# Perceiver layer: masked cross-attention, causal self-attention and quantised feed-forward network

A Trainium2 kernel in raw Bass, and a series of changes to it. Each change is traced through the code, then its result is given.

A first pass walks 14 blocks of 896 context rows: the scalar and GpSimd engines (for block 0 the scalar and vector engines) split each block into a high and a low part, and the tensor engine projects keys into `ps_k` and values into `ps_v` and scores query groups for a row maximum. The scalar engine evacuates both projections, the vector engine derives the low key part with `low_keys` and takes maxima, and the sync engine stores the results in DRAM scratch. A second pass reloads keys into `k_stack`, where three of every four partitions hold high or low copies, and reloads values into `v_in`; halves stored without a low part are separated by `split_stack`. Self-attention and the feed-forward part follow. Each engine has its own program, and explicit counting semaphores such as `hi_ready`, `lo_ready`, `stack_split` and `q_spread` order them.

## The inputs

The reference program's inputs, by name, type and shape:

~~~text
x: float32 [1, 128, 256]
ctx_1024: float32 [1, 12544, 256]
mask_BxSxS2_bf0: bool [1, 128, 12544]
L0_xattn_Wq: float32 [256, 256]
L0_xattn_bq: float32 [256]
L0_xattn_Wk: float32 [256, 256]
L0_xattn_bk: float32 [256]
L0_xattn_Wv: float32 [256, 256]
L0_xattn_bv: float32 [256]
L0_attn_Wqvk: float32 [256, 768]
L0_attn_Wo: float32 [256, 256]
L0_ffn_w_gate: float32 [768, 256]
L0_ffn_w_up: float32 [768, 256]
L0_ffn_w_down: float32 [256, 768]
~~~

## The kernel

This version passes the check below. Parts that the changes do not touch are left out, as marked.

~~~python
import concourse.bass as bass
from concourse import mybir
from contextlib import ExitStack
H = 16
HD = 16
D = H * HD
Q = 128
SK = 12544
F = 768
P = 128
DC = D // P
KT = SK // P
T = 7
NB = KT // T
BK = T * P
HK = BK // 2
HT = H // DC
PR = H // 2
SLOTS = 3
STRIDE = SLOTS + 1
SR = 96
VW = HD + 1
TILE_ROWS = P // 4
PAIR_ROWS = P // 2
MAX_ROWS = (32, 96)
NG = H // 2
PIECES = 4
UP = (4, 4, 6)
NU = len(UP)
ORDER = [(t, a) for m in range(DC) for t in range(T) for a in range(m * PR // DC, (m + 1) * PR // DC)]
GROUPS = [ORDER[g + sum(UP[:w]):g + sum(UP[:w + 1])] for g in range(0, T * PR, sum(UP)) for w in range(NU)]
UNITS = len(GROUPS)
HU = UNITS // DC
SLOTS_P = 2 * NU
WHOLE = 1
RAW = PR // 2
V_TILES = [range(t, min(t + 2, T)) for t in range(0, T, 2)]
NV = len(V_TILES)
PROJECTIONS = (("k", 0, 0), None, ("v", 0), None, ("k", 0, 1), None, ("v", 1), None,
               ("k", 1, 0), None, ("v", 2), None, ("k", 1, 1), None, ("v", 3), None)
ROOT_GUESS = 1597463007.0
LEAST = -3.0e38
MAGIC = 12582912.0
TILE_PARTS = (slice(0, 1), slice(1, 3), slice(3, 6))
EPS = 1e-5
BIG = -float(2 ** 60)
BLOCK = 32
FT = F // P
FH = F // 2
LAG = NG // 2
PREPARE_SLOT = 9
WARM_FIRST = 9
WARM_OPEN = 2
WARM_FOLD = 23
WARM_PASS = 5
WARM_SELF = (0, 0, 0, 1)
WARM = (14, 10, 7, 8, 9, 13, 6, 2)
def perceiver_layer(nc: bass.Bass, x_d, ctx_d, maskn_d, maskt_d, wqn_d, wqr_d, bqn_d, bqr_d, wk_d, bk_d, wv_d, bv_d,
                    wqvk_d, wo_d, wgate_d, wup_d, wdown_d, eye_d, headmask_d, pairmask_d, causal_d, out_d):
    f32, f32r, bf16 = mybir.dt.float32, mybir.dt.float32r, mybir.dt.bfloat16
    i32, u8 = mybir.dt.int32, mybir.dt.uint8
    ALU, ACT, AX = mybir.AluOpType, mybir.ActivationFunctionType, mybir.AxisListType
    k_hi_d = nc.dram_tensor("k_hi_scratch", [NB, DC, P, BK], f32, kind="Internal").ap()
    k_lo_d = nc.dram_tensor("k_lo_scratch", [NB, DC, P, BK], f32, kind="Internal").ap()
    v_d = nc.dram_tensor("v_scratch", [NB, P, T * H * VW], f32, kind="Internal").ap()
    with ExitStack() as stack_of_contexts:
        enter = stack_of_contexts.enter_context
        def sb(name, shape, dt=f32):
            return enter(nc.sbuf_tensor(name, shape, dt))
        def sem(name):
            return enter(nc.semaphore(name))
# ... lines 72 to 77 left out
        WN = 3 * DC * F
# ... lines 79 to 136 left out
        ps_a = enter(nc.psum_tensor("ps_a", [P, 7, 512], f32))
        ps_k = enter(nc.psum_tensor("ps_k", [P, 512], f32))
        ps_v = ps_a[:, 6, :]
        UNIT_BANK = [sum(UP[:n]) // 2 for n in range(NU)]
# ... lines 141 to 210 left out
        def first_piece(tile, n):
            c, half = n % 2, slice(n // 2 * HK, (n // 2 + 1) * HK)
            return tile[:, c, half]
        def group_heads(u):
            m, e, n = u // 4, u // 2 % 2, u % 2
            rows = ((2, 3), (0, 1)) if n == 0 else ((0, 1), (2, 3))
            return [[(j, m * HT + 2 * j + e) for j in part] for part in rows]
        def copied_rows(u):
            return running[:, 2 * (u ^ 1):2 * (u ^ 1) + 2, :]
        def pair_scores(u, w):
            bank = w * (2 + 2 * (u % 2))
            return ps_a[:, bank:bank + 2, 0:HK]
        def cell(u, k, ab):
            if UP[u % NU] == 4:
                return ab, k
            if ab == 0:
                return (1, k) if k < 2 else (0, k - 2)
            return (2, k) if k < 4 else (1, k - 2)
        def max_rows(ab, part):
            row, a = MAX_ROWS[ab], part * PR // 2
            return (q_stack[row:row + 1, a:a + PR // 2, ab, :],
                    ps_a[row:row + 1, 3 + 2 * part:5 + 2 * part, :].rearrange("p n (a b q) -> p (n a) b q", a=2, b=2)[:, :, ab, :])
        def split_first(s, m):
            return m == 0 or isinstance(s, int) and s < WHOLE
        def low_keys_done(s, m, n):
            if isinstance(s, int) and s < WHOLE:
                return (s * DC + m) * 2 + n + 1
            return s * 2 + WHOLE * 2 + n + 1
        def scored_in(slot):
            u = slot // 2
            return (1, u + LAG) if u < LAG else (0, u - LAG)
        block = enter(nc.Block())
        @block.sync
        def _(sp):
# ... lines 245 to 261 left out
            for slot in range(1, STRIDE):
                sp.dma_start(row_mask[slot::STRIDE, 0:2], pairmask_d[0:2 * HD, :]).then_inc(rows_in, 16)
            sp.dma_start(row_mask[SLOTS::STRIDE, 2:4], pairmask_d[0:2 * HD, :]).then_inc(rows_in, 16)
            sp.dma_start(ctx_bufs[1], ctx_d[1]).then_inc(ctx_in[1], 16)
            sp.dma_start(bv[:], bv_d).then_inc(bv_in, 16)
            sp.dma_start(wqvk[:], wqvk_d).then_inc(attn_w_in, 16)
            sp.dma_start(wo[:], wo_d).then_inc(attn_w_in, 16)
            def load(s, par):
                sp.wait_ge(ctx_split, (s - 1) * PIECES)
                sp.dma_start(ctx_bufs[par], ctx_d[s]).then_inc(ctx_in[par], 16)
            def store_keys(s, par, m):
                sp.wait_ge(hi_ready, (s * DC + m + 1) * 2)
                sp.dma_start(k_hi_d[s, m], k_hi[:, par, m, :].bitcast(f32)).then_inc(hi_stored[par][m], 16)
                if split_first(s, m):
                    sp.wait_ge(lo_ready, low_keys_done(s, m, 1))
                    sp.dma_start(k_lo_d[s, m], k_lo[:, m, :].bitcast(f32)).then_inc(lo_stored[m], 16)
            def store_values(s, par):
                sp.wait_ge(v_evacuated, s * NV + NV)
                sp.dma_start(v_d[s], v_new[:, par].rearrange("p t h w -> p (t h w)")).then_inc(v_stored[par], 16)
            def move(s, par):
                load(s + 2, par)
                store_keys(s, par, 0)
                store_keys(s, par, 1)
                store_values(s, par)
            for s in range(2):
                move(s, s)
            with sp.Fori(2, NB // 2) as i:
                for par in range(2):
                    move(i * 2 - 2 + par, par)
            def load_keys(b, par, m):
                for slot in range(1, STRIDE):
                    src = (k_lo_d if slot == 2 and split_first(b, m) else k_hi_d)[b, m]
                    sp.dma_start(k_stack[slot::STRIDE, par, m * PR // 2:(m + 1) * PR // 2, :].bitcast(f32),
                                 src.rearrange("(p r) k -> r p k", r=2 * HD)).then_inc(stack_in[par][m], 16)
            def load_values(b, par):
                sp.dma_start(v_in[:, par * T * H * VW:(par + 1) * T * H * VW], v_d[b]).then_inc(v_back[par], 16)
            def wait_keys_stored(b):
                for m in range(DC):
                    sp.wait_ge(hi_stored[b][m], 16)
                    if split_first(b, m):
                        sp.wait_ge(lo_stored[m], 16 * (b + 1))
            wait_keys_stored(0)
            for m in range(DC):
                load_keys(0, 0, m)
            for par in range(2):
                for m in range(DC):
                    store_keys(NB - 2 + par, par, m)
                store_values(NB - 2 + par, par)
            sp.wait_ge(w_split, 2)
            sp.wait_ge(q_spread, 8)
            sp.wait_ge(v_stored[0], 16)
            load_values(0, 0)
            wait_keys_stored(1)
# ... lines 315 to 319 left out
            for m in range(DC):
                for par in range(2):
                    sp.wait_ge(hi_stored[par][m], 16 * NB // 2)
                sp.wait_ge(lo_stored[m], 16 * (WHOLE if m else NB))
            for par in range(2):
                sp.wait_ge(v_stored[par], 16 * NB // 2)
# ... lines 326 to 340 left out
        def _(pool):
# ... lines 342 to 346 left out
            for n, (fill, value) in enumerate(fills[:-2]):
                nc.gpsimd.memset(fill, value).then_inc(consts_set, 1)
                pool.wait_ge(consts_set, n + 1)
            def split_context(s, par, first):
                for n in range(PIECES):
                    pool.wait_ge(ctx_hi_ready, s * PIECES + n + 1)
                    if not first:
                        pool.wait_ge(run_taken, (s - 2) * NG + LAG + 2 * n)
                    c, half = n // 2, slice(n % 2 * HK, (n % 2 + 1) * HK)
                    nc.gpsimd.tensor_tensor(ctx_lo[:, par, c, half], ctx_bufs[par][:, c * BK:(c + 1) * BK][:, half],
                                            ctx_hi[:, par, c, half].bitcast(f32), ALU.subtract).then_inc(ctx_split, 1)
            def load_rows(s, par, first):
                if not first:
                    pool.wait_ge(mask_in[par], (s - par) * 8)
                    pool.wait_ge(max_scored, (s - 1) * NG)
                pool.dma_start(mask_b[:, par, :], maskn_d[s].bitcast(u8)).then_inc(mask_in[par], 16)
            def spread_queries(ab):
                nc.gpsimd.tensor_scalar(q_stack[:, :, ab, :], qr, row_mask[:, ab:ab + 1], 1.0, ALU.mult,
                                        ALU.mult).then_inc(q_spread, 1)
                nc.gpsimd.tensor_scalar(qh, qr, row_mask[:, 2 + ab:3 + ab], 1.0, ALU.mult, ALU.mult).then_inc(q_spread, 1)
                pool.wait_ge(q_spread, 4 * ab + 1)
                nc.gpsimd.tensor_scalar(q_stack[:, :, ab, :], q_stack[:, :, ab, :].bitcast(f32), row_mask[:, 4:5], 1.0,
                                        ALU.mult, ALU.mult).then_inc(q_spread, 1)
                pool.wait_ge(q_spread, 4 * ab + 3)
                nc.gpsimd.tensor_tensor(q_stack[:, :, ab, :], q_stack[:, :, ab, :].bitcast(f32), qh,
                                        ALU.add).then_inc(q_spread, 1)
                pool.wait_ge(q_spread, 4 * ab + 4)
            pool.wait_ge(mask_all_in[1], 16)
            load_rows(0, 0, True)
            load_rows(1, 1, True)
            pool.wait_ge(ctx_split, PIECES)
            split_context(1, 1, True)
            pool.wait_ge(q_copied, 1)
            pool.wait_ge(rows_ready, 1)
            spread_queries(0)
            spread_queries(1)
            split_context(2, 0, False)
            load_rows(2, 0, False)
            for n, (fill, value) in enumerate(fills[-2:]):
                nc.gpsimd.memset(fill, value).then_inc(consts_set, 1)
                pool.wait_ge(consts_set, len(fills) - 1 + n)
            split_context(3, 1, False)
            load_rows(3, 1, False)
            with pool.Fori(2, NB // 2) as i:
                split_context(i * 2, 0, False)
                load_rows(i * 2, 0, False)
                split_context(i * 2 + 1, 1, False)
                load_rows(i * 2 + 1, 1, False)
            pool.wait_ge(v_projected, NB * NV)
            pool.wait_ge(ctx_split, NB * PIECES)
            nc.gpsimd.memset(k_stack[:, 1, :, :].bitcast(f32), 1.0).then_inc(consts_set, 1)
            pool.wait_ge(max_scored, NB * NG)
            for b in range(2):
                pool.wait_ge(mask_in[b], NB * 8)
                pool.dma_start(mask_b[:, b, :], maskt_d[b].bitcast(u8)).then_inc(mask_t_in[b], 16)
            with pool.Fori(1, NB // 2) as i:
                for par in range(2):
                    b = i * 2 + par
                    pool.wait_ge(mask_t_in[par], i * 16)
                    pool.wait_ge(scored, (b - 1) * UNITS)
                    pool.dma_start(mask_b[:, par, :], maskt_d[b].bitcast(u8)).then_inc(mask_t_in[par], 16)
        @block.scalar
        def _(act):
            def high_piece(s, par, n):
                c, half = n // 2, slice(n % 2 * HK, (n % 2 + 1) * HK)
                act.wait_ge(ctx_in[par], s * 8 + par * 8)
                nc.scalar.copy(ctx_hi[:, par, c, half], ctx_bufs[par][:, c * BK:(c + 1) * BK][:, half]).then_inc(ctx_hi_ready, 1)
            def root(nth):
                act.wait_ge(variance_ready, nth)
                nc.scalar.activation(small[:, 2:3], stats[:, 9:10], ACT.Sqrt, bias=magic[:, 2:3]).then_inc(root_ready, 1)
            def high_weights(part, arrived):
                act.wait_ge(arrived, 16)
                nc.scalar.copy(w_hi[:, part].rearrange("p c n -> p (c n)"),
                               w_kv[:, part * DC * D:(part + 1) * DC * D]).then_inc(w_high, 1)
            act.wait_ge(consts_set, 6)
            nc.scalar.activation(stats[:, 20:21], magic[:, 0:1], ACT.Sqrt)
# ... lines 423 to 427 left out
            high_weights(0, wk_in)
            for n in range(PIECES):
                act.wait_ge(first_in[n // 2], 16)
                nc.scalar.copy(first_piece(ctx_hi[:, 0], n), first_piece(ctx_bufs[0].rearrange("p (c k) -> p c k", c=DC), n)
                               ).then_inc(ctx_hi_ready, 1)
            high_weights(1, wv_in)
            act.wait_ge(bk_in, 16)
            def evacuate_keys(s, par, m, n, first):
                act.wait_ge(k_projected, (s * DC + m) * 2 + n + 1)
                if not first and n == 0:
                    act.wait_ge(hi_stored[par][m], (s - par) * 8)
                keys = k_hi[:, par, m, n * HK:(n + 1) * HK]
                nc.scalar.activation(keys if split_first(s, m) else keys.bitcast(f32), ps_k[:, 0:HK], ACT.Identity,
                                     bias=bk[:, m:m + 1]).then_inc(hi_ready, 1)
            def evacuate_values(s, par, k):
                act.wait_ge(v_projected, s * NV + k + 1)
                tiles = V_TILES[k]
                nc.scalar.copy(v_new[:, par, tiles[0]:tiles[-1] + 1, :, 0:HD],
                               ps_v[:, 0:len(tiles) * D].rearrange("p (t h d) -> p t h d", t=len(tiles), h=H)
                               ).then_inc(v_evacuated, 1)
            def copy_scores(s, u):
                act.wait_ge(max_scored, s * NG + u + 1)
                if isinstance(s, int) and s == 0:
                    nc.scalar.copy(copied_rows(u), pair_scores(u, 0)).then_inc(run_taken, 1)
                else:
                    act.wait_ge(run_taken, s * NG + u - 1)
                    nc.scalar.copy(staged[:, u % 2], pair_scores(u, 0)).then_inc(max_copied, 1)
            def evacuate(s, par, first=False, ahead=2):
# ... lines 456 to 458 left out
                for slot, work in enumerate(PROJECTIONS):
# ... lines 460 to 463 left out
                        continue
                    if work[0] == "v":
                        evacuate_values(s, par, work[1])
                        if first and work[1] == 0:
                            nc.scalar.mul(big_eye[:], eye[:], BIG).then_inc(eyes_set, 1)
                            nc.scalar.copy(eye_b[:], eye[:]).then_inc(eyes_set, 1)
                        if first and work[1] == 1:
                            high_piece(1, 1, 0)
                            high_piece(1, 1, 1)
                            act.wait_ge(q_projected, 2)
                            nc.scalar.copy(qr.rearrange("p a q -> p (a q)"),
                                           ps_a[:, 4:6, :].rearrange("p a n -> p (a n)")).then_inc(q_copied, 1)
                            high_piece(1, 1, 2)
                            high_piece(1, 1, 3)
                    else:
                        evacuate_keys(s, par, work[1], work[2], isinstance(s, int) and s < 2)
                        if first and slot == 0:
                            act.wait_ge(bq_in, 16)
                            nc.scalar.mul(bqs[:], bqn[:], HD ** -0.5).then_inc(bias_ready, 1)
                            act.wait_ge(bias_ready, 1)
                            act.wait_ge(q_projected, 1)
                            for m in range(DC):
                                nc.scalar.activation(x3[:, m * Q:(m + 1) * Q], ps_a[:, 1, m * Q:(m + 1) * Q], ACT.Identity,
                                                     bias=bqs[:, m:m + 1], scale=HD ** -0.5).then_inc(x3_ready, 1)
                    of_last, u = scored_in(slot)
                    if not (of_last and first):
                        copy_scores(s - of_last, u)
                    if not first and ahead > 0 and slot in (2, 6, 10):
                        if slot == 2:
                            act.wait_ge(v_projected, s * NV)
                        high_piece(s + 1, 1 - par, slot // 4 + 1)
                    if ahead > 1 and slot == 14:
                        act.wait_ge(v_projected, s * NV + 3)
                        high_piece(s + 2, par, 0)
            evacuate(0, 0, first=True)
            evacuate(1, 1)
            with act.Fori(1, NB // 2 - 1) as i:
                evacuate(i * 2, 0)
                evacuate(i * 2 + 1, 1)
            evacuate(NB - 2, 0, ahead=1)
            evacuate(NB - 1, 1, ahead=0)
            for u in range(LAG, NG):
                copy_scores(NB - 1, u)
            act.wait_ge(q_spread, 8)
            for part in range(2):
                act.wait_ge(max_rows_ready, 2 * part + 2)
                nc.scalar.mul(*max_rows(0, part), 1.0).then_inc(first_rows_set, 1)
            for par in range(2):
                act.wait_ge(v_stored[par], 16 * NB // 2)
# ... lines 513 to 524 left out
            act.wait_ge(k2_projected, 1)
            nc.scalar.copy(k2_t.rearrange("p m k -> p (m k)"), ps_v[:, 0:D]).then_inc(k2_copied, 1)
            act.wait_ge(v2_projected, 1)
            nc.scalar.copy(v2_sb[:, :, 0:HD], ps_a[:, 5, 0:D].rearrange("p (h d) -> p h d", h=H)).then_inc(v2_copied, 1)
# ... lines 529 to 535 left out
            act.wait_ge(transposed, 3)
            nc.scalar.copy(xt[:, :, :].rearrange("p c q -> p (c q)"), ps_k[:, 0:D]).then_inc(transposed_copied, 1)
            act.wait_ge(gate_scale_ready, 1)
            nc.scalar.activation(gate_q[:, FH:F], ps_a[:, 3, 0:FH], ACT.Identity, bias=magic[:, 0:1],
# ... lines 540 to 547 left out
            act.wait_ge(up_clipped, 1)
            nc.scalar.activation(up_q, up_q, ACT.Identity, bias=magic[:, 1:2]).then_inc(up_unshifted, 1)
            act.wait_ge(up_unshifted, 1)
            act.wait_ge(both_scales_ready, 1)
# ... lines 552 to 561 left out
        def _(dve):
            steps = [0]
            def link(instruction):
                steps[0] += 1
                instruction.then_inc(dve_steps, 1)
                dve.wait_ge(dve_steps, steps[0])
# ... lines 568 to 577 left out
            def copy_turned(nth, psum):
                dve.wait_ge(transposed, nth)
                nc.vector.tensor_copy(xt[:, :, :].rearrange("p c q -> p (c q)"), psum).then_inc(transposed_copied, 1)
            nc.vector.memset(row_mask[:], 0.0).then_inc(row_mask_clear, 1)
            dve.wait_ge(x_in, 16)
            layernorm_by_root(1, x0[:]).then_inc(normed, 1)
            copy_turned(1, ps_a[:, 0, 0:D])
            def low_piece(n):
                dve.wait_ge(ctx_hi_ready, n + 1)
                nc.vector.tensor_tensor(first_piece(ctx_lo[:, 0], n), first_piece(ctx_bufs[0].rearrange("p (c k) -> p c k", c=DC), n),
                                        first_piece(ctx_hi[:, 0], n).bitcast(f32), ALU.subtract).then_inc(ctx_split, 1)
            def low_weights(part):
                dve.wait_ge(w_high, part + 1)
                nc.vector.tensor_tensor(w_lo[:, part].rearrange("p c n -> p (c n)"), w_kv[:, part * DC * D:(part + 1) * DC * D],
                                        w_hi[:, part].rearrange("p c n -> p (c n)").bitcast(f32),
                                        ALU.subtract).then_inc(w_split, 1)
# ... lines 594 to 598 left out
            def low_keys(s, par, m, n):
                half = slice(n * HK, (n + 1) * HK)
                dve.wait_ge(hi_ready, (s * DC + m) * 2 + n + 1)
                if n == 0 and not (isinstance(s, int) and s == 0):
                    dve.wait_ge(lo_stored[m], s * 16)
                nc.vector.scalar_tensor_tensor(k_lo[:, m, half], ps_k[:, 0:HK], bk[:, m:m + 1],
                                               k_hi[:, par, m, half].bitcast(f32), ALU.add,
                                               ALU.subtract).then_inc(lo_ready, 1)
# ... lines 607 to 612 left out
            nc.vector.tensor_tensor(q_pair[:, :, :, :].rearrange("p e m q -> p e (m q)"),
                                    x3[:, :].unsqueeze(1).to_broadcast([P, 2, D]),
                                    parity_mask[:, :].unsqueeze(2).to_broadcast([P, 2, D]), ALU.mult).then_inc(q_ready, 1)
            nc.vector.memset(row_max, LEAST).then_inc(row_max_ready, 1)
            def ask_flag(n):
                dve.wait_ge(mask_all_in[n], 16)
                nc.vector.tensor_reduce(flag_f[:, n:n + 1], mask_all[:, n * SK // 8:(n + 1) * SK // 8], AX.X,
                                        ALU.max).then_inc(flag_asked, 1)
# ... lines 621 to 625 left out
            link(nc.vector.tensor_scalar(row_mask[:, 5:6], row_mask[:, 5:6], -2.0, None, ALU.mult))
            nc.vector.tensor_tensor(row_mask[:, 4:5], row_mask[:, 4:5], row_mask[:, 5:6], ALU.add).then_inc(rows_ready, 1)
            dve.wait_ge(flag_summed, 1)
            nc.vector.tensor_scalar(flag_i[0:1, 0:1], ps_a[0:1, 3, 0:1], 0.0, None, ALU.is_gt).then_inc(flag_ready, 1)
            def maximum(s, par, u):
                known = isinstance(s, int)
                dve.wait_ge(max_scored, s * NG + u + 1)
                nc.vector.tensor_reduce(block_max[:, 2 * u:2 * u + 2, par], pair_scores(u, 1), AX.X, ALU.max).then_inc(max_taken, 1)
                if not (known and s == 0):
                    if u % LAG == 0:
                        dve.wait_ge(run_taken, (s - 1) * NG + LAG + u)
                    dve.wait_ge(max_copied, (s - 1) * NG + u + 1)
                    nc.vector.tensor_tensor(copied_rows(u), copied_rows(u), staged[:, u % 2], ALU.max).then_inc(run_taken, 1)
            def fold_block_maxima(s, par):
                dve.wait_ge(max_taken, s * NG + NG)
                dve.wait_ge(row_max_ready, s + 1)
                nc.vector.tensor_tensor(row_max, row_max, block_max[:, :, par], ALU.max).then_inc(row_max_ready, 1)
            def step(s, par, slots=range(0, H, 2)):
                for slot in slots:
                    work = PROJECTIONS[slot]
                    if work[0] == "k" and split_first(s, work[1]):
                        low_keys(s, par, work[1], work[2])
                    of_last, u = scored_in(slot)
                    maximum(s - of_last, (1 - par) if of_last else par, u)
                    if u == NG - 1:
                        fold_block_maxima(s - 1, 1 - par)
# ... lines 652 to 667 left out
            nc.vector.tensor_reduce(neg_max[:], block_max[:, :, :], AX.X, ALU.max,
                                    negate=True).then_inc(row_max_ready, 1)
            dve.wait_ge(q_spread, 8)
            for part in range(2):
                dve.wait_ge(max_rows_ready, 2 * part + 2)
                nc.vector.tensor_scalar(*max_rows(1, part), 1.0, None, ALU.mult).then_inc(second_rows_set, 1)
            link(nc.vector.tensor_reduce(slot_is[:], eye[:, :].rearrange("p (r s) -> p s r", s=STRIDE), AX.X, ALU.add))
            link(nc.vector.tensor_scalar(hi_sign[:], slot_is[:, 2:3], -2.0, 1.0, ALU.mult, ALU.add))
# ... lines 676 to 678 left out
            def arrived(b):
                dve.wait_ge(stack_in[b % 2][1], b // 2 * 48 + 48)
            def round_row(b, n):
                done = (b - WHOLE) * RAW + n
                if done >= len(signed):
                    dve.wait_ge(stack_split, WHOLE * RAW + done - len(signed) + 1)
                nc.vector.tensor_scalar(signed[done % len(signed)], k_stack[:, b % 2, PR - RAW + n, :].bitcast(f32),
                                        hi_sign[:], slot_is[:, 0:1], ALU.mult, ALU.add).then_inc(rounded, 1)
            def split_stack(b):
                arrived(b)
                round_row(b, 0)
                for n in range(RAW):
                    if n + 1 < RAW:
                        round_row(b, n + 1)
                    done = (b - WHOLE) * RAW + n
                    dve.wait_ge(rounded, done + 1)
                    row = k_stack[:, b % 2, PR - RAW + n, :]
                    nc.vector.scalar_tensor_tensor(row, row.bitcast(f32), slot_is[:, 2:3], signed[done % len(signed)].bitcast(f32),
                                                   ALU.mult, ALU.add).then_inc(stack_split, 1)
            for b in range(WHOLE):
                arrived(b)
                nc.vector.memset(peak[:, b:b + 1], 0.0).then_inc(stack_split, RAW)
            for b in range(WHOLE, 2):
                split_stack(b)
            dve.wait_ge(ffn_w_in, 48)
            scale_b = w_scale[:, :].unsqueeze(2).to_broadcast([P, WN // BLOCK, BLOCK])
            rec_b = w_rec[:, :].unsqueeze(2).to_broadcast([P, WN // BLOCK, BLOCK])
            link(nc.vector.tensor_reduce(w_scale[:], w_blocks, AX.X, ALU.max, apply_absolute_value=True))
            link(nc.vector.tensor_scalar(w_scale[:], w_scale[:], 1.0 / 7.0, 1e-12, ALU.mult, ALU.max))
            link(nc.vector.reciprocal(w_rec[:], w_scale[:]))
            link(nc.vector.tensor_tensor(w_blocks, w_blocks, rec_b, ALU.mult))
            split_stack(2)
            link(nc.vector.tensor_scalar(w_raw, w_raw, MAGIC, MAGIC, ALU.add, ALU.subtract))
            link(nc.vector.tensor_scalar(w_raw, w_raw, 7.0, -8.0, ALU.min, ALU.max))
            split_stack(3)
            link(nc.vector.tensor_tensor(w_blocks, w_blocks, scale_b, ALU.mult))
# ... lines 715 to 736 left out
            nc.vector.tensor_tensor(q2_split.rearrange("p e m q -> p e (m q)"),
                                    ps_a[:, 4, 0:D].unsqueeze(1).to_broadcast([P, 2, D]),
                                    parity_mask[:, :].unsqueeze(2).to_broadcast([P, 2, D]), ALU.mult).then_inc(q2_copied, 1)
            for j in range(4):
                dve.wait_ge(self_scored, 1)
# ... lines 742 to 756 left out
            dve.wait_ge(wv_turned, 1)
            nc.vector.tensor_copy(xt[:, :, :].rearrange("p c q -> p (c q)"), ps_k[:, 0:D]).then_inc(wv_copied, 1)
            dve.wait_ge(wo_done, 1)
            link(nc.vector.tensor_tensor(x2[:], ps_x[:, 0:D], x1[:], ALU.add))
            def ask_peak(views):
                for n, view in enumerate(views):
                    last = nc.vector.tensor_reduce(peak[:, n:n + 1], view, AX.X, ALU.max, apply_absolute_value=True)
                last.then_inc(peak_ready, 1)
            def scales(nth, count, at):
                dve.wait_ge(peak_spread, nth)
                link(nc.vector.tensor_reduce(small[:, at:at + 1], ps_x[:, 0:count * P], AX.X, ALU.max))
                link(nc.vector.tensor_scalar(small[:, at:at + 1], small[:, at:at + 1], 1.0 / 32767.0, 1e-12,
                                             ALU.mult, ALU.max))
                return nc.vector.reciprocal(small[:, at + 1:at + 2], small[:, at:at + 1])
            def shift_up(dst, src, at):
                return nc.vector.tensor_scalar(dst, src, small[:, at + 1:at + 2], MAGIC, ALU.mult, ALU.add)
            def limit(dst):
                return nc.vector.tensor_scalar(dst, dst, MAGIC + 32767.0, MAGIC - 32768.0, ALU.min, ALU.max)
# ... lines 775 to 781 left out
            link(limit(turned_rows))
            nc.vector.tensor_scalar(turned_rows, turned_rows, MAGIC, small[:, 8:9], ALU.subtract, ALU.mult).then_inc(rows_rounded, 1)
            up_ps, gate_ps = ps_a[:, 0:2, 0:FH], ps_a[:, 2:4, 0:FH]
            for n in range(2):
# ... lines 786 to 792 left out
            link(limit(gate_q))
            nc.vector.tensor_scalar(gate_q, gate_q, MAGIC, small[:, 8:9], ALU.subtract, ALU.mult).then_inc(gate_ready, 1)
            dve.wait_ge(ffn_projected, 4)
            ask_peak([up_ps[:, n, :] for n in range(2)])
# ... lines 797 to 814 left out
            for n, part in enumerate(TILE_PARTS):
# ... lines 816 to 823 left out
                link(nc.vector.tensor_scalar(columns, columns, MAGIC + 32767.0, MAGIC, ALU.min, ALU.subtract))
                nc.vector.tensor_tensor(columns, columns, gate_sign[:, at], ALU.mult).then_inc(part_ready, 1)
            dve.wait_ge(down_done, 1)
            nc.vector.scalar_tensor_tensor(x3[:], ps_k[:, 0:D], small[:, 8:9], x2[:], ALU.mult, ALU.add).then_inc(result_ready, 1)
        @block.tensor
        def _(pe):
            part_pairs = ((w_hi, ctx_hi), (w_hi, ctx_lo), (w_lo, ctx_hi))
            terms = [(w, part, c) for w, part in part_pairs for c in range(DC)]
            def project_keys(s, par, m, n):
                very_first = isinstance(s, int) and s == 0 and m == 0 and n == 0
                if not very_first:
# ... lines 835 to 838 left out
                    if split_first(last_s, last_m):
                        pe.wait_ge(lo_ready, low_keys_done(last_s, last_m, last_n))
                    else:
                        pe.wait_ge(hi_ready, (s * DC + m) * 2 + n)
                for k, (w, part, c) in enumerate(terms):
                    if very_first:
                        pe.wait_ge((ctx_hi_ready, ctx_split, w_split)[k // DC], c + 1 if k < 2 * DC else 1)
                    last = nc.tensor.matmul(ps_k[:, 0:HK], w[:, 0, c, m * P:(m + 1) * P],
                                            part[:, par, c, n * HK:(n + 1) * HK], start=(k == 0), stop=(k == len(terms) - 1))
                last.then_inc(k_projected, 1)
            def project_values(s, par, k):
# ... lines 850 to 855 left out
                last.then_inc(v_projected, 1)
            def project(s, par, slot):
                work = PROJECTIONS[slot]
                if work is None:
                    return
                if work[0] == "k":
                    project_keys(s, par, *work[1:])
                else:
                    project_values(s, par, work[1])
            def score_for_max(s, par, u, masked):
                m, n = u // 4, u % 2
                if u % LAG == 0:
                    pe.wait_ge(hi_ready, (s * DC + m + 1) * 2)
                if isinstance(s, int) and s * NG + u == 1:
                    pe.wait_ge(q_copied, 1)
                if u == 0 and masked:
                    pe.wait_ge(mask_in[par], (s - par) * 8 + 16)
                opening = isinstance(s, int) and s * NG + u - 1 < NG
                if opening and s * NG + u > 0:
                    pe.wait_ge(run_taken, s * NG + u)
                if not opening:
                    pe.wait_ge(max_copied, (s - 1) * NG + u)
                if not (opening and s * NG + u < 2):
                    pe.wait_ge(max_taken, s * NG + u - 1)
                keys = slice(n * HK, (n + 1) * HK)
                outs = []
                for w, part in enumerate(group_heads(u)):
                    for at, (j, head) in enumerate(part):
                        rows = slice(j * TILE_ROWS, (j + 1) * TILE_ROWS)
                        outs.append(pair_scores(u, w)[:, at, :])
                        last = nc.tensor.matmul(outs[-1], q_pair[rows, head % 2, m, :], k_upper[rows, par, m, keys],
                                                start=True, stop=not masked, skip_group_check=True)
                if masked:
                    for out in outs:
                        last = nc.tensor.matmul(out, big_eye[:], mask_b[:, par, keys], start=False, stop=True,
                                                skip_group_check=True)
                last.then_inc(max_scored, 1)
            def keep_clock(bank, count):
                for _ in range(count):
                    nc.tensor.matmul(bank, zeros_b[:, 0:P], zeros_b[:], start=True, stop=True)
            pe.wait_ge(consts_set, 1)
            keep_clock(ps_v, WARM_FIRST)
            pe.wait_ge(normed, 1)
            pe.wait_ge(eye_in, 16)
            for c in range(DC):
                last = nc.tensor.transpose(ps_a[:, 0, c * Q:(c + 1) * Q], xn[:, c * P:(c + 1) * P], eye[:])
            last.then_inc(transposed, 1)
            keep_clock(ps_v, WARM_OPEN)
            pe.wait_ge(w_high, 1)
            project(0, 0, 0)
            pe.wait_ge(transposed_copied, 1)
            pe.wait_ge(wqn_in, 16)
            for m in range(DC):
                for c in range(DC):
                    last = nc.tensor.matmul(ps_a[:, 1, m * Q:(m + 1) * Q], wqn[:, c, m * P:(m + 1) * P], xt[:, c, :],
                                            start=(c == 0), stop=(c == DC - 1))
            last.then_inc(q_projected, 1)
            pe.wait_ge(w_split, 2)
            project(0, 0, 2)
            pe.wait_ge(ctx_split, PIECES)
            project(0, 0, 4)
            project(0, 0, 6)
            pe.wait_ge(x3_ready, DC)
# ... lines 919 to 931 left out
            def attend(masked):
                pe.wait_ge(q_ready, 1)
                pe.wait_ge(eyes_set, 2)
                def slots(s, par, which):
                    for slot in which:
                        project(s, par, slot)
                        of_last, u = scored_in(slot)
                        score_for_max(s - of_last, (1 - par) if of_last else par, u, masked)
                def step(s, par):
                    pe.wait_ge(ctx_split, (s + 1) * PIECES)
                    slots(s, par, range(0, H, 2))
                score_for_max(0, 0, 0, masked)
                slots(0, 0, range(H - 2 * LAG + 2, H, 2))
                step(1, 1)
                pe.wait_ge(lo_ready, low_keys_done(1, 0, 1))
                with pe.Fori(1, NB // 2) as i:
                    step(i * 2, 0)
                    step(i * 2 + 1, 1)
                for u in range(LAG, NG):
                    score_for_max(NB - 1, 1, u, masked)
                pe.wait_ge(hi_ready, NB * DC * 2)
                keep_clock(attended, WARM_FOLD)
                pe.wait_ge(row_max_ready, NB + 1)
                pe.wait_ge(v_evacuated, NB * NV)
                columns = [head for u in range(NG) for _, head in group_heads(u)[1]]
                for h in range(H):
                    last = nc.tensor.matmul(ps_a[MAX_ROWS[h % 2]:MAX_ROWS[h % 2] + 1, 3 + h // 4, (h % 4) * Q:(h % 4 + 1) * Q], neg_max[:, columns.index(h):columns.index(h) + 1], eye_b[:],
# ... lines 959 to 961 left out
                nc.tensor.matmul(attended, zeros_b[:, 0:P], zeros_b[:], start=True, stop=True,
                                 skip_group_check=True).then_inc(prob_slots_free, SLOTS_P)
                pe.wait_ge(q_spread, 8)
                pe.wait_ge(consts_set, 8)
                def score(b_par, u, shared):
# ... lines 967 to 984 left out
                    last.then_inc(scored, 1)
                def add_up(b_par, u, slot):
                    for k in range(2 * len(GROUPS[u])):
                        t, a = GROUPS[u][k // 2]
# ... lines 989 to 996 left out
                def arrive(b, par, m):
                    if m == 0:
                        pe.wait_ge(stack_in[par][m], (b - par) * 24 + 48)
                    else:
                        pe.wait_ge(stack_split, (b + 1) * RAW)
                    if masked and m == 0:
                        pe.wait_ge(mask_t_in[par], (b - par) * 8 + 16)
# ... lines 1004 to 1042 left out
                def turn_rows(nth):
                    pe.wait_ge(normed, nth)
                    for c in range(DC):
                        last = nc.tensor.transpose(ps_k[:, c * Q:(c + 1) * Q], xn[:, c * P:(c + 1) * P], eye[:])
                    last.then_inc(transposed, 1)
# ... lines 1048 to 1054 left out
                def project_rows(out, at):
                    for c in range(DC):
                        last = nc.tensor.matmul(out, wqvk[:, c, at:at + P], xt[:, c, :], start=(c == 0), stop=(c == DC - 1))
                    return last
# ... lines 1059 to 1077 left out
                def causal_terms(js):
                    for j in js:
                        nc.tensor.matmul(flipped_banks[j], causal_b[:], big_eye[:].unsqueeze(1).to_broadcast([P, 4, Q]),
                                         start=True, stop=False, skip_group_check=True)
# ... lines 1082 to 1088 left out
                def lower(j):
                    pe.wait_ge(self_max_ready, j + 1)
                    for n in range(4):
                        at = 4 * j + n
                        last = nc.tensor.matmul(flipped_banks[j][:, n * Q:(n + 1) * Q], self_max[:, at:at + 1].to_broadcast([P, P]),
                                                eye_b[:], start=False, stop=True, skip_group_check=True)
                    last.then_inc(self_lowered, 1)
                def attend_self(j):
                    pe.wait_ge(self_exp, j + 1)
                    for n in range(4):
                        h = n // 2 * HT + 2 * j + n % 2
                        last = nc.tensor.matmul(ps_a[32 * n:32 * n + VW, j // 2, j * Q:(j + 1) * Q], v2_sb[:, h, :], s_probs_t[:, j, n, :],
                                                start=True, stop=True, skip_group_check=True)
                    return last
# ... lines 1103 to 1123 left out
                def spread_peaks(nth, count):
                    pe.wait_ge(peak_ready, nth)
                    for n in range(count):
                        last = nc.tensor.matmul(ps_x[:, n * P:(n + 1) * P], peak[:, n:n + 1].to_broadcast([P, P]), eye[:],
                                                start=True, stop=True)
                    last.then_inc(peak_spread, 1)
# ... lines 1130 to 1161 left out
def kernel(x, ctx_1024, mask_BxSxS2_bf0, L0_xattn_Wq, L0_xattn_bq, L0_xattn_Wk, L0_xattn_bk, L0_xattn_Wv, L0_xattn_bv,
# ... lines 1163 to 1166 left out
    def chunks(w):
        return np.ascontiguousarray(np.asarray(w).reshape(-1, P, np.asarray(w).shape[1]).transpose(1, 0, 2))
    def squares(w):
        n_out, n_in = np.asarray(w).shape
        w = np.asarray(w).reshape(n_out // 32, 32, n_in // P, P // 32, 32)
        return w.transpose(3, 1, 2, 0, 4).reshape(P, n_in // P * n_out)
    def words(a):
        return np.ascontiguousarray(a).view(np.int32)
# ... lines 1175 to 1202 left out
    for name, a in arrays.items():
        a = np.ascontiguousarray(a)
        inputs[f"in_{name}"] = a
        args.append(nc.dram_tensor(f"in_{name}", a.shape, mybir.dt.from_np(a.dtype), kind="ExternalInput").ap())
    out = nc.dram_tensor("out", (Q, D), mybir.dt.float32, kind="ExternalOutput").ap()
# ... lines 1208 to 1211 left out
~~~

## The check

Each version is built for the chip and then run in the instruction-level simulator with its race detector on. The run must end, and the outputs must be finite and agree with the reference within bounds. A version can fail by a data race (a PSUM bank conflict among them), a semaphore race, a deadlock, NaN or inf, wrong values, a read of memory that it has not written, or a refusal by the build. The simulator fills memory that was never written with NaN and refuses most reads of bytes that still belong to an earlier tile.

## Change 1, to the kernel above

~~~diff
--- before.py
+++ after.py
@@ -32,7 +32,7 @@
 UNITS = len(GROUPS)
 HU = UNITS // DC
 SLOTS_P = 2 * NU
-WHOLE = 1
+WHOLE = 2
 RAW = PR // 2
 V_TILES = [range(t, min(t + 2, T)) for t in range(0, T, 2)]
 NV = len(V_TILES)
~~~

The change raises `WHOLE` from 1 to 2, so that block 1's keys for both `m` take the `k_lo` path and the `split_stack` loop over `range(WHOLE, 2)` is empty. Two things are to be checked: whether `low_keys` has finished every read of `ps_k` before `project_keys` in the `pe.Fori` overwrites it, and whether `stack_split` and `rounded` reach every count waited for.

With `WHOLE = 2`, `split_first(1, 1)` is true, so `low_keys` reads `ps_k[:, 0:HK]` for all eight halves of blocks 0 and 1, and each read raises `lo_ready` by one. Ahead of the loop, `low_keys_done(1, 0, 1)` is (1 * 2 + 0) * 2 + 1 + 1 = 6. The loop's first projection, block 2's first half, follows block 1's `m` = 1, `n` = 1. For a loop register `split_first` holds only at `m == 0`, so the `else` branch waits for `hi_ready` at 8.

The eighth `low_keys` starts on that same count. `score_for_max(1, 1, 3)` asks `max_taken` for 10, reached at slot 10, and the `ctx_split` count of 12 that `step` asks for rests on `run_taken` at 10, also from slot 10, while this `low_keys` stands at slot 12. The matmul and the vector read therefore meet unordered in one bank, which the Trainium skill (PSUM — Partial Sum Buffer) says the hardware does not arbitrate.

`stack_split` gets 4 + 4 = 8 from two memsets. In `split_stack(2)`, `done` starts at 0, so its `rounded` and `stack_split` waits are met.

Verdict: it fails with a data race.

Result: the version failed with a data race.

~~~text
PsumBankConflict: PSUM bank conflict (core 0): PE WRITE(ps_k) and the earlier DVE READ(ps_k) both use PSUM bank 7, partitions 0-31, and nothing orders them: the earlier instruction is DVE instruction #45 and engine PE is only synchronized with DVE instructions through #44. Two engines may not access one 2048-byte PSUM bank within the same 32-partition quadrant at the same time, reads included and whether or not their bytes overlap (here partitions 0-127 on DVE and 0-127 on PE): the bank is one single-ported RAM per partition and the hardware does not arbitrate. On trn2 the NEFF runs to completion and NRT reports TRAINIUM_NC_ERROR_TYPE_PSUM_COLLISION (NRT_EXEC_COMPLETED_WITH_ERR, code 1004), a colliding read can return corrupted data and a colliding Activation or DVE write is mostly dropped; measured for every pairing of a PE write, an Activation read or write and a DVE read or write in one block, clean across quadrants and across banks. Order the two with a semaphore wait, or put them on different banks. (neuron-cc's scheduler fences such pairs, in a pass concourse does not run; Tile serializes the accesses to each PSUM bank.)
[cut]
~~~

## Change 2, to the kernel above

~~~diff
--- before.py
+++ after.py
@@ -32,7 +32,7 @@
 UNITS = len(GROUPS)
 HU = UNITS // DC
 SLOTS_P = 2 * NU
-WHOLE = 1
+WHOLE = 2
 RAW = PR // 2
 V_TILES = [range(t, min(t + 2, T)) for t in range(0, T, 2)]
 NV = len(V_TILES)
@@ -283,7 +283,7 @@
                 store_keys(s, par, 0)
                 store_keys(s, par, 1)
                 store_values(s, par)
-            for s in range(2):
+            for s in range(WHOLE):
                 move(s, s)
             with sp.Fori(2, NB // 2) as i:
                 for par in range(2):
@@ -298,8 +298,7 @@
             def wait_keys_stored(b):
                 for m in range(DC):
                     sp.wait_ge(hi_stored[b][m], 16)
-                    if split_first(b, m):
-                        sp.wait_ge(lo_stored[m], 16 * (b + 1))
+                    sp.wait_ge(lo_stored[m], 16 * (b + 1))
             wait_keys_stored(0)
             for m in range(DC):
                 load_keys(0, 0, m)
@@ -437,7 +436,7 @@
                 if not first and n == 0:
                     act.wait_ge(hi_stored[par][m], (s - par) * 8)
                 keys = k_hi[:, par, m, n * HK:(n + 1) * HK]
-                nc.scalar.activation(keys if split_first(s, m) else keys.bitcast(f32), ps_k[:, 0:HK], ACT.Identity,
+                nc.scalar.activation(keys if first or m == 0 else keys.bitcast(f32), ps_k[:, 0:HK], ACT.Identity,
                                      bias=bk[:, m:m + 1]).then_inc(hi_ready, 1)
             def evacuate_values(s, par, k):
                 act.wait_ge(v_projected, s * NV + k + 1)
@@ -698,8 +697,6 @@
             for b in range(WHOLE):
                 arrived(b)
                 nc.vector.memset(peak[:, b:b + 1], 0.0).then_inc(stack_split, RAW)
-            for b in range(WHOLE, 2):
-                split_stack(b)
             dve.wait_ge(ffn_w_in, 48)
             scale_b = w_scale[:, :].unsqueeze(2).to_broadcast([P, WN // BLOCK, BLOCK])
             rec_b = w_rec[:, :].unsqueeze(2).to_broadcast([P, WN // BLOCK, BLOCK])
@@ -943,7 +940,7 @@
                 score_for_max(0, 0, 0, masked)
                 slots(0, 0, range(H - 2 * LAG + 2, H, 2))
                 step(1, 1)
-                pe.wait_ge(lo_ready, low_keys_done(1, 0, 1))
+                pe.wait_ge(lo_ready, WHOLE * DC * 2)
                 with pe.Fori(1, NB // 2) as i:
                     step(i * 2, 0)
                     step(i * 2 + 1, 1)
~~~

The change raises `WHOLE` to 2, rewrites the conditions in `wait_keys_stored` and `evacuate_keys`, drops the `range(WHOLE, 2)` loop, and makes the tensor engine wait for `WHOLE * DC * 2` on `lo_ready`. Two things are to be checked: whether `lo_stored` reaches each count that `wait_keys_stored` now asks for, and whether `low_keys` has finished reading `ps_k` before the `pe.Fori` overwrites it.

`move` runs for `s` = 0 and 1, and `split_first` is true there for both `m`, so `store_keys` adds 16 to `lo_stored[0]` and `lo_stored[1]` in each block. They reach 16, then 32. `wait_keys_stored` asks 16 * (b + 1), which is 16 and 32, and the closing wait asks 32 for `m` = 1. The caller of `evacuate_keys` passes `isinstance(s, int) and s < 2`, so `first or m == 0` picks the same type as `split_first`. The deleted loop covered `range(2, 2)`. Two memsets bring `stack_split` to 8.

`low_keys` runs 2 * 2 * 2 = 8 times over blocks 0 and 1, each time after `hi_ready` reports the scalar copy of that half. The wait for `WHOLE * DC * 2` = 8 thus covers both readers of the last half before the loop writes `ps_k`. Inside the loop, `low_keys_done(s, 0, 0)` is 2s + 5, and 8 + 2(s - 2) + 1 is the same number. Halves with `m` = 1 are read there only by the scalar copy, which `hi_ready` orders.

Verdict: it passes the check.

Result: the version passed the check.

## Change 3, on top of change 2

~~~diff
--- before.py
+++ after.py
@@ -50,7 +50,9 @@
 LAG = NG // 2
 PREPARE_SLOT = 9
 WARM_FIRST = 9
-WARM_OPEN = 2
+WARM_OPEN = 4
+WARM_QUERY = 2
+WARM_FLAG = 3
 WARM_FOLD = 23
 WARM_PASS = 5
 WARM_SELF = (0, 0, 0, 1)
@@ -900,6 +902,7 @@
             keep_clock(ps_v, WARM_OPEN)
             pe.wait_ge(w_high, 1)
             project(0, 0, 0)
+            keep_clock(ps_v, WARM_QUERY)
             pe.wait_ge(transposed_copied, 1)
             pe.wait_ge(wqn_in, 16)
             for m in range(DC):
@@ -938,7 +941,10 @@
                     pe.wait_ge(ctx_split, (s + 1) * PIECES)
                     slots(s, par, range(0, H, 2))
                 score_for_max(0, 0, 0, masked)
-                slots(0, 0, range(H - 2 * LAG + 2, H, 2))
+                project(0, 0, H - 2 * LAG + 2)
+                keep_clock(ps_a[:, 4, :], WARM_FLAG)
+                score_for_max(0, 0, 1, masked)
+                slots(0, 0, range(H - 2 * LAG + 4, H, 2))
                 step(1, 1)
                 pe.wait_ge(lo_ready, WHOLE * DC * 2)
                 with pe.Fori(1, NB // 2) as i:
~~~

The change adds `keep_clock` matmuls: two more at the opening, two into `ps_v` after the first key projection, and three into `ps_a[:, 4, :]` before `score_for_max(0, 0, 1, masked)`. Two things are to be checked: whether `ps_v` holds nothing unread when the `WARM_QUERY` matmuls write it, and whether the copy into `qr` has finished reading `ps_a[:, 4:6, :]` before the `WARM_FLAG` matmuls write.

`ps_v` is `ps_a[:, 6, :]`. At the `WARM_QUERY` matmuls it holds only what earlier `keep_clock` runs wrote. Its first reader, `evacuate_values(0, 0, 0)`, waits for `v_projected` at 1, which `project(0, 0, 2)` raises further down the same queue. Nothing unread is overwritten there, nor by the longer `WARM_OPEN` run.

The scalar engine reads `ps_a[:, 4:6, :]` into `qr` and then raises `q_copied`. That copy stands behind `evacuate_values` of the second value group and two `high_piece` calls that wait for `ctx_in[1]`. The tensor engine's `pe.wait_ge(q_copied, 1)` is inside `score_for_max`, at `s * NG + u == 1`, because unit 1 is the first to use banks 4 and 5.

The new order is `score_for_max(0, 0, 0)` on banks 0 to 3, `project(0, 0, 10)`, then three matmuls into bank 4, then that wait. The previous reader of `ps_v`, which the projection reuses, precedes the copy on the scalar queue, so a guard on it does not cover the copy. `keep_clock` has no wait. The matmuls collide with the copy in bank 4, or replace queries not yet copied.

Verdict: it fails with a data race.

Result: the version failed with a data race.

~~~text
PsumBankConflict: PSUM bank conflict (core 0): PE WRITE(ps_a) and the earlier Activation READ(ps_a) both use PSUM bank 4, partitions 0-31, and nothing orders them: the earlier instruction is Activation instruction #22 and engine PE is only synchronized with Activation instructions through #19. Two engines may not access one 2048-byte PSUM bank within the same 32-partition quadrant at the same time, reads included and whether or not their bytes overlap (here partitions 0-127 on Activation and 0-127 on PE): the bank is one single-ported RAM per partition and the hardware does not arbitrate. On trn2 the NEFF runs to completion and NRT reports TRAINIUM_NC_ERROR_TYPE_PSUM_COLLISION (NRT_EXEC_COMPLETED_WITH_ERR, code 1004), a colliding read can return corrupted data and a colliding Activation or DVE write is mostly dropped; measured for every pairing of a PE write, an Activation read or write and a DVE read or write in one block, clean across quadrants and across banks. Order the two with a semaphore wait, or put them on different banks. (neuron-cc's scheduler fences such pairs, in a pass concourse does not run; Tile serializes the accesses to each PSUM bank.)
[cut]
~~~

## Change 4, to the kernel above

~~~diff
--- before.py
+++ after.py
@@ -698,8 +698,6 @@
             for b in range(WHOLE):
                 arrived(b)
                 nc.vector.memset(peak[:, b:b + 1], 0.0).then_inc(stack_split, RAW)
-            for b in range(WHOLE, 2):
-                split_stack(b)
             dve.wait_ge(ffn_w_in, 48)
             scale_b = w_scale[:, :].unsqueeze(2).to_broadcast([P, WN // BLOCK, BLOCK])
             rec_b = w_rec[:, :].unsqueeze(2).to_broadcast([P, WN // BLOCK, BLOCK])
~~~

The change deletes the loop that calls `split_stack(b)` for `b` in `range(WHOLE, 2)`, with `WHOLE` left at 1. Two things are to be checked: whether the counts of `stack_split` and `rounded` that `split_stack(2)` and its `round_row` calls wait for are reached, and whether block 1's last `RAW` rows in `k_stack` are split before the matmuls that `arrive` guards read them.

Two printed places raise `stack_split`, both on the vector engine: the memset adds `RAW` = 4 per block in `range(WHOLE)`, and `split_stack` adds one per row. With `WHOLE` at 1 and the loop gone, the count is 4 and `rounded` is 0 when `split_stack(2)` begins. There `done` is (2 - 1) * 4 = 4. With up to four buffers in `signed`, `round_row(2, 0)` asks `stack_split` for 4 + 4 - len(signed) + 1, at least 5. With five, `round_row(2, 1)` asks for 5; with more, `dve.wait_ge(rounded, done + 1)` asks for 5 after two roundings.

The missing counts come only from later instructions of the same queue, which is parked. On the tensor engine, `arrive` for block 1, `m` = 1 asks `stack_split` for (1 + 1) * 4 = 8 against 4, so it parks as well and `scored` stops rising.

Block 1's `m` = 1 keys come from `k_hi_d` into all three slots, because `split_first(1, 1)` is false, and no line now separates rows 4 to 7. That is a second fault. The matmuls that read those rows stand behind the wait for 8, so the stall is met first.

Verdict: it deadlocks.

Result: the version deadlocked.

~~~text
DeadlockException: Deadlock detected!
simulate(): machine quiescent with 31 timeline(s) still parked — deadlock:
  core 0 I-1102: parked on SemWait { wait: SyncWait { sync_type: semaphore, id: 165, ant_name: Some("scored"), wait_mode: sem_ge_reg, wait_value: None, wait_reg: Some("Activation_tmp_1099") }, receive_overhead_ns: 4 }
  core 0 I-1503: parked on SemWait { wait: SyncWait { sync_type: semaphore, id: 158, ant_name: Some("stack_split"), wait_mode: sem_ge_imm, wait_value: Some(6), wait_reg: None }, receive_overhead_ns: 7 }
  core 0 I-1505: parked on DeviceAcquire { device: Engine { engine: DVE, component: WAIT_STAGE }, role: OTHER, parts: DeviceParts { mask: 65535, mode: 0 } }
  core 0 I-1507: parked on DeviceAcquire { device: Engine { engine: DVE, component: WAIT_STAGE }, role: OTHER, parts: DeviceParts { mask: 65535, mode: 0 } }
[cut]
~~~
